# Output-projection bias of the second attention layer moved to a three-part BF16 split, staged in spare YT space and gathered into a three-row operand

A Trainium2 kernel in raw Bass, reviewed for correctness before it was run.

## The reference

~~~python
import numpy as np
import jax
import jax.numpy as jnp
def _softmax(x, axis=-1):
    return jax.nn.softmax(x, axis=axis)
def _gelu(x):
    return jax.nn.gelu(x, approximate=True)
def _silu(x):
    return jax.nn.silu(x)
def _sigmoid(x):
    return jax.nn.sigmoid(x)
def _layernorm(x, axis=-1, eps=1e-05):
    m = jnp.mean(x, axis=axis, keepdims=True)
    v = jnp.var(x, axis=axis, keepdims=True)
    return (x - m) / jnp.sqrt(v + eps)
def _scatter_add(tgt, idx, src, axis=0):
    return tgt.at[idx].add(src)
def _segment_sum(src, seg, n):
    return jax.ops.segment_sum(src, seg, n)
kernel_name = 'mk_recurrent_d2_jaxref_r8_1ba477'
def setup_inputs(seed: int=0):
    np.random.seed(seed)
    _w = jnp.asarray
    def _L0_attn_setup():
        import jax, jax.numpy as jnp
        import numpy as np
        B, L, D, H = (4, 512, 256, 16)
        HD = D // H
        EPS = 1e-09
        def phi(x):
            return jax.nn.elu(x) + 1.0
        key = jax.random.key(seed)
        k1, k2, k3 = jax.random.split(key, 3)
        x = jax.random.normal(k1, (B, L, D), dtype=jnp.float32)
        W_qkv = jax.random.normal(k2, (3 * D, D), dtype=jnp.float32) * D ** (-0.5)
        W_out = jax.random.normal(k3, (D, D), dtype=jnp.float32) * D ** (-0.5)
        return {'x': x, 'W_qkv': W_qkv, 'W_out': W_out}
    _L0_attn_in = _L0_attn_setup()
    def _L0_ffn_setup():
        import jax, jax.numpy as jnp
        import numpy as np
        EPS = 1e-08
        def ternary_quantize(w):
            threshold = 0.7 * jnp.mean(jnp.abs(w), axis=-1, keepdims=True)
            q = jnp.where(w > threshold, 1.0, jnp.where(w < -threshold, -1.0, 0.0)).astype(w.dtype)
            return w + jax.lax.stop_gradient(q - w)
        key = jax.random.key(seed)
        k1, k2, k3 = jax.random.split(key, 3)
        B, S, D_in, D_out = (4, 256, 256, 256)
        x = jax.random.normal(k1, (B, S, D_in), dtype=jnp.float32)
        bound = np.sqrt(6.0 / D_in)
        weight = jax.random.uniform(k2, (D_out, D_in), dtype=jnp.float32, minval=-bound, maxval=bound)
        bias = jax.random.normal(k3, (D_out,), dtype=jnp.float32) * 0.01
        return {'x': x, 'weight': weight, 'bias': bias}
    _L0_ffn_in = _L0_ffn_setup()
    def _L1_attn_setup():
        import jax, jax.numpy as jnp
        import numpy as np
        B, S, D, H = (2, 256, 256, 16)
        HD = D // H
        NEG = jnp.float32(-1000000000.0)
        key = jax.random.key(seed)
        ks = jax.random.split(key, 6)
        slopes = np.array([2 ** (-8.0 * (i + 1) / H) for i in range(H)], dtype=np.float32)
        return {'hidden_states': jax.random.normal(ks[0], (B, S, D), jnp.float32), 'qkv_w': jax.random.normal(ks[1], (3 * D, D), jnp.float32) * (1.0 / np.sqrt(D)), 'qkv_b': jax.random.normal(ks[2], (3 * D,), jnp.float32) * 0.01, 'out_w': jax.random.normal(ks[3], (D, D), jnp.float32) * (1.0 / np.sqrt(D)), 'out_b': jax.random.normal(ks[4], (D,), jnp.float32) * 0.01, 'alibi_slopes': jnp.asarray(slopes)}
    _L1_attn_in = _L1_attn_setup()
    def _L1_ffn_setup():
        import jax, jax.numpy as jnp
        import numpy as np
        NUM_EXPERTS = 8
        TOP_K = 2
        key = jax.random.key(seed)
        ks = jax.random.split(key, 7)
        B, S, H, I, E = (4, 256, 256, 256, NUM_EXPERTS)
        sc = 0.02
        return {'hidden_states': jax.random.normal(ks[0], (B, S, H), dtype=jnp.float32), 'gate_w': jax.random.normal(ks[1], (E, H), dtype=jnp.float32) * sc, 'gate_b': jax.random.normal(ks[2], (E,), dtype=jnp.float32) * sc, 'w1': jax.random.normal(ks[3], (E, 2 * I, H), dtype=jnp.float32) * sc, 'b1': jax.random.normal(ks[4], (E, 2 * I), dtype=jnp.float32) * sc, 'w2': jax.random.normal(ks[5], (E, H, I), dtype=jnp.float32) * sc, 'b2': jax.random.normal(ks[6], (E, H), dtype=jnp.float32) * sc}
    _L1_ffn_in = _L1_ffn_setup()
    _d = {'L0_attn_x': _L0_attn_in['x'], 'L0_attn_W_qkv': _L0_attn_in['W_qkv'], 'L0_attn_W_out': _L0_attn_in['W_out'], 'L0_ffn_weight': _L0_ffn_in['weight'], 'L0_ffn_bias': _L0_ffn_in['bias'], 'L1_attn_qkv_w': _L1_attn_in['qkv_w'], 'L1_attn_qkv_b': _L1_attn_in['qkv_b'], 'L1_attn_out_w': _L1_attn_in['out_w'], 'L1_attn_out_b': _L1_attn_in['out_b'], 'L1_attn_alibi_slopes': _L1_attn_in['alibi_slopes'], 'L1_ffn_gate_w': _L1_ffn_in['gate_w'], 'L1_ffn_gate_b': _L1_ffn_in['gate_b'], 'L1_ffn_w1': _L1_ffn_in['w1'], 'L1_ffn_b1': _L1_ffn_in['b1'], 'L1_ffn_w2': _L1_ffn_in['w2'], 'L1_ffn_b2': _L1_ffn_in['b2']}
    _x0 = _d['L0_attn_x']
    _d['L0_attn_x'] = jax.random.normal(jax.random.fold_in(jax.random.key(seed), 1), (1, 2048, 256), dtype=_x0.dtype)
    del _x0
    return _d
def reference(L0_attn_x, L0_attn_W_qkv, L0_attn_W_out, L0_ffn_weight, L0_ffn_bias, L1_attn_qkv_w, L1_attn_qkv_b, L1_attn_out_w, L1_attn_out_b, L1_attn_alibi_slopes, L1_ffn_gate_w, L1_ffn_gate_b, L1_ffn_w1, L1_ffn_b1, L1_ffn_w2, L1_ffn_b2):
    def _L0_attn_ref(x, W_qkv, W_out):
        import jax, jax.numpy as jnp
        import numpy as np
        B, L, D, H = (4, 512, 256, 16)
        HD = D // H
        EPS = 1e-09
        def phi(x):
            return jax.nn.elu(x) + 1.0
        b, l, d = x.shape
        qkv = x @ W_qkv.T
        q, k, v = jnp.split(qkv, 3, axis=-1)
        q = q.reshape(b, l, H, HD).transpose(0, 2, 1, 3)
        k = k.reshape(b, l, H, HD).transpose(0, 2, 1, 3)
        v = v.reshape(b, l, H, HD).transpose(0, 2, 1, 3)
        q = phi(q)
        k = phi(k)
        kv_cumsum = jnp.cumsum(k * v, axis=2)
        k_cumsum = jnp.cumsum(k, axis=2)
        out = q * kv_cumsum / (q * k_cumsum + EPS)
        out = out.transpose(0, 2, 1, 3).reshape(b, l, d)
        return out @ W_out.T * HD ** (-0.5)
    def _L0_ffn_ref(x, weight, bias):
        import jax, jax.numpy as jnp
        import numpy as np
        EPS = 1e-08
        def ternary_quantize(w):
            threshold = 0.7 * jnp.mean(jnp.abs(w), axis=-1, keepdims=True)
            q = jnp.where(w > threshold, 1.0, jnp.where(w < -threshold, -1.0, 0.0)).astype(w.dtype)
            return w + jax.lax.stop_gradient(q - w)
        q_weight = ternary_quantize(weight)
        return jnp.einsum('bsi,oi->bso', x, q_weight) + bias
    def _L1_attn_ref(hidden_states, qkv_w, qkv_b, out_w, out_b, alibi_slopes):
        import jax, jax.numpy as jnp
        import numpy as np
        B, S, D, H = (2, 256, 256, 16)
        HD = D // H
        NEG = jnp.float32(-1000000000.0)
        b, s, d = hidden_states.shape
        qkv = hidden_states @ qkv_w.T + qkv_b
        q, k, v = jnp.split(qkv, 3, axis=-1)
        q = q.reshape(b, s, H, HD)
        k = k.reshape(b, s, H, HD)
        v = v.reshape(b, s, H, HD)
        scale = 1.0 / np.sqrt(HD)
        scores = jnp.einsum('bqhd,bkhd->bhqk', q, k) * scale
        pos = jnp.arange(s)
        rel = (pos[None, :] - pos[:, None]).astype(jnp.float32)
        bias = alibi_slopes[:, None, None] * rel
        causal = pos[None, :] <= pos[:, None]
        scores = jnp.where(causal[None, None], scores + bias[None], NEG)
        attn = jax.nn.softmax(scores, axis=-1)
        out = jnp.einsum('bhqk,bkhd->bqhd', attn, v).reshape(b, s, d)
        out = out @ out_w.T + out_b
        return out
    def _L1_ffn_ref(hidden_states, gate_w, gate_b, w1, b1, w2, b2):
        import jax, jax.numpy as jnp
        import numpy as np
        NUM_EXPERTS = 8
        TOP_K = 2
        B, S, H = hidden_states.shape
        x = hidden_states.reshape(-1, H)
        logits = x @ gate_w.T + gate_b
        top_vals, top_idx = jax.lax.top_k(logits, TOP_K)
        routing = jax.nn.softmax(top_vals.astype(jnp.float32), axis=-1).astype(x.dtype)
        out = jnp.zeros_like(x)
        E = w1.shape[0]
        for e in range(E):
            h = x @ w1[e].T + b1[e]
            x_glu = h[:, 0::2]
            x_lin = h[:, 1::2]
            y = x_glu * jax.nn.sigmoid(1.702 * x_glu) * (x_lin + 1.0)
            ye = y @ w2[e].T + b2[e]
            we = jnp.sum(routing * (top_idx == e), axis=-1)
            out = out + ye * we[:, None]
        return out.reshape(B, S, H)
    x = L0_attn_x
    xn = _layernorm(x, axis=-1)
    s = _L0_attn_ref(xn, L0_attn_W_qkv, L0_attn_W_out)
    g = _silu(_L0_ffn_ref(xn, L0_ffn_weight, L0_ffn_bias))
    x = x + s * g
    xn = _layernorm(x, axis=-1)
    s = _L1_attn_ref(xn, L1_attn_qkv_w, L1_attn_qkv_b, L1_attn_out_w, L1_attn_out_b, L1_attn_alibi_slopes)
    g = _silu(_L1_ffn_ref(xn, L1_ffn_gate_w, L1_ffn_gate_b, L1_ffn_w1, L1_ffn_b1, L1_ffn_w2, L1_ffn_b2))
    x = x + s * g
    return x
_drawn_inputs = setup_inputs
def setup_inputs(seed=0):
    import zlib
    import numpy as np
    out = dict(_drawn_inputs(seed))
    spreads = {}
    factors = {'L0_ffn_bias': 8.0,
     'L1_attn_qkv_w': 6.798,
     'L1_attn_qkv_b': 8.0,
     'L1_attn_out_w': 6.313,
     'L1_attn_out_b': 200.0,
     'L1_attn_alibi_slopes': 8.0,
     'L1_ffn_gate_w': 7.262,
     'L1_ffn_gate_b': 8.0,
     'L1_ffn_w1': 6.836,
     'L1_ffn_b1': 8.0,
     'L1_ffn_w2': 6.656,
     'L1_ffn_b2': 8.0}
    for name, (base, spread) in spreads.items():
        noise = np.random.default_rng([zlib.crc32(name.encode()), seed]).standard_normal(out[name].shape)
        drawn = base * np.exp(spread * noise) if base else spread * noise
        out[name] = jnp.asarray(drawn.astype(out[name].dtype))
    for name, factor in factors.items():
        out[name] = (out[name] * factor).astype(out[name].dtype)
    return out
~~~

## The kernel before

This version passed the check below.

Parts that the change does not touch are left out, as marked.

~~~python
from contextlib import ExitStack
import concourse.bass as bass
from concourse import mybir
F32, F16, BF16, I32 = mybir.dt.float32, mybir.dt.float16, mybir.dt.bfloat16, mybir.dt.int32
ALU = mybir.AluOpType
ACT = mybir.ActivationFunctionType
AX = mybir.AxisListType
P = 128
S, D = 2048, 256
H, HD = 16, 16
KK = D // P
NT = S // P
CH = 512
NC = S // CH
TC = CH // P
E, I = 8, 256
WS = 16.0
LN_EPS = 1e-5
L0_EPS = 1e-9
POS = 12
LOADS = (((0, 1, 3), (1, 1, 2), (2, 1, 1)), ((0, 3, 1), (0, 2, 1), (0, 1, 1)))
ROWS_A = POS + 6 * HD
ROWS_B = ROWS_A + 3
ROWS8 = POS * H // 2
ORDER = (0, 1, 2, 3)
PAIRS = H // 2
TILES = [2 * TC * (a + 1) for a in ORDER]
OFF = [sum(TILES[:s]) for s in range(NC)]
PER_PAIR = sum(TILES)
TOTAL = PAIRS * PER_PAIR
QUADS = 4
RING = 8
LEAD = 44
LAG = 3
WIDE = 44
SLOTS = 256
BLOCKS = (2 * S + E * (SLOTS - 1)) // SLOTS
FIRST_BLOCK, EVERY = 92, 20
# ... lines 39 to 53 left out
TURN_AT = {chunk_end(m) - 1 + 5: m for m in range(NC * PAIRS)}
HEADS_AT = {chunk_end(m) - 1 + LEAD + 11: m for m in range(NC * PAIRS)}
BLOCK_AT = {FIRST_BLOCK + EVERY * b: b for b in range(BLOCKS)}
DOWN_AT = {n + 18: b for n, b in BLOCK_AT.items()}
FETCH_AT = {n - 20: b for n, b in BLOCK_AT.items()}
STORE_AT = {n + 1: b for n, b in DOWN_AT.items()}
STEPS = TOTAL + LEAD
END_PAIRS = [2 * c + r for c in ORDER for r in range(2)]
MARKED, GAP, PLACED, EXPERTS_KNOWN, SORTED = 3, 8, 21, 24, 28
END_AT = {650: 0, 655: 1, 661: 2, 665: 3, 675: 4, 679: 5}
ADD_AT = {FIRST_BLOCK + EVERY * BLOCKS + 24 + 3 * n: t
          for n, t in enumerate([2 * q + r for q in END_PAIRS for r in range(2)])}
GATHERS = 5
# ... lines 67 to 70 left out
def build(nc, x, w_qkv0, w_out0, w_ffn, b_ffn, w_qkv1, b_qk1, b_v1, w_out1, b_out1, slopes, pos_rows, pick,
          masks, ident, sel, table, gate_w, gate_b, w1, b1, w2, b2, out):
    ctx = ExitStack()
    with ctx:
        def sb(name, shape, dt=F32):
            return ctx.enter_context(nc.sbuf_tensor(name, shape, dt))
        def sem(name):
            return ctx.enter_context(nc.semaphore(name))
        XO = sb("XO", [P, NT, D])
        ACC = sb("ACC", [P, NT, D])
        XT = sb("XT", [P, 2, KK, S], F16)
        W1 = sb("W1", [P, 2, E * 1024], F16)
        W1H, W1L = W1[:, 0, :], W1[:, 1, :]
        WB = sb("WB", [P, 2, 2048])
        VV = sb("VV", [P, NT, D])
        OPS = sb("OPS", [P, 4, 2, S], BF16)
        PR = sb("PR", [P, RING + 1, CH])
        YT = sb("YT", [P, 2, KK, CH])
        U = sb("U", [P, 2, CH])
        VS = sb("VS", [P, 4, NT, HD + 1])
        WO1 = sb("WO1", [P, KK, D])
        POSR = sb("POSR", [ROWS8, 2, S], BF16)
        PICK = sb("PICK", [ROWS8, 2, 4])
        SLB = sb("SLB", [ROWS8, 2])
        SLR = sb("SLR", [ROWS8, 2])
        SLP = sb("SLP", [ROWS8, 3, 2], BF16)
        SCL = sb("SCL", [ROWS8, 2, 2])
        MASK = sb("MASK", [P, 6, P], BF16)
        IDN = sb("IDN", [P, P])
        SEL = sb("SEL", [P, 2 * HD + 2])
        MV = sb("MV", [P, NT, 2])
        BST = sb("BST", [P, TC, 6])
        RSTD = sb("RSTD", [P, NT])
        VEPS = sb("VEPS", [P, NT])
        HALF = sb("HALF", [P, NT])
        ONE1 = sb("ONE1", [1, 2, P])
        ONES = sb("ONES", [P, 1])
        ZERO = sb("ZERO", [P, P], BF16)
        NIL = sb("NIL", [P, 1])
        ONEB = sb("ONEB", [P, CH], BF16)
        NAUGHT = PR[:, RING, :].bitcast(F16)[:, 0:2 * D]
        BROW = sb("BROW", [1, 3 * D + E])
        BQK = sb("BQK", [P, 4])
        CAR = sb("CAR", [P, 4, 1])
        TG = sb("TG", [P, 2, 2, CH])
        PM = sb("PM", [P, 2, 2, TC, NC])
        NM = sb("NM", [P, 2, 2, TC])
        NR = sb("NR", [P, 2, 2, 2, TC])
        NP = sb("NP", [P, 2, 2, 3, TC], BF16)
        MT = sb("MT", [24, 2, P], BF16)
        RC = sb("RC", [P, 2, TC, 2])
        GW = sb("GW", [P, KK, E])
        LG = sb("LG", [P, NT, E])
        TOP = sb("TOP", [P, 4, NT])
        WTS = sb("WTS", [P, 2, NT])
        HOT = sb("HOT", [P, E, NT], BF16)
        SLOT = sb("SLOT", [P, 2, NT], I32)
        EXPERT = sb("EXPERT", [P, 24], I32)
        B1 = sb("B1", [P, E, 2, 2])
        B1S = sb("B1S", [P, E, 3, 2])
        BB = sb("BB", [P, 2, 3, 2])
        ops32 = OPS[:, :, :, :].rearrange("p a b s -> p (a b s)").bitcast(F32)
        EX = ops32[:, 0:2048].rearrange("p (m n) -> p m n", m=4)
        RE = ops32[:, 2048:4096].rearrange("p (m n) -> p m n", m=4)
        PH = ops32[:, 4096:6144].rearrange("p (m n) -> p m n", m=4)
        KV = ops32[:, 6144:7168].rearrange("p (m n) -> p m n", m=2)
        KC = ops32[:, 7168:8192].rearrange("p (m n) -> p m n", m=2)
        pr32 = PR[:, :, :].rearrange("p r n -> p (r n)")
        STG = pr32[:, 2560:4608]
        NUM = pr32[:, 0:1024].rearrange("p (m n) -> p m n", m=2)
        DEN = pr32[:, 1024:2048].rearrange("p (m n) -> p m n", m=2)
        yt32 = YT[:, :, :, :].rearrange("p a b n -> p (a b n)")
        w2flat = WB[:, :, :].rearrange("p b n -> p (b n)")
        XTH, XTL = XT[:, 0], XT[:, 1]
        TH, GT = TG[:, 0], TG[:, 1]
        WQG = 3 * D + E
        WQH = w2flat[:, 0:WQG].bitcast(F16).rearrange("p (k n) -> p k n", k=KK)
        u32 = U[:, :, :].rearrange("p a n -> p (a n)")
        RT = u32[:, 0:512].rearrange("p (a t e) -> p a t e", a=4, t=NT)
        RUN = u32[:, 512:640]
        PLACE = u32[:, 640:768]
        FULL = u32[:, 768:960].rearrange("p (b e) -> p b e", b=24)
        NBLK, UPTO, BASE = u32[:, 960:968], u32[:, 968:976], u32[:, 976:984]
        FSLOT = u32[:, 984:1016].rearrange("p (a t) -> p a t", a=2)
        WQL = w2flat[:, WQG:2 * WQG].bitcast(F16).rearrange("p (k n) -> p k n", k=KK)
        TAB = pr32[:, S + D:S + D + E * NT + 8 + 24 + E * E]
        TQ = YT[:, 0]
        KVC = YT[:, 0]
        XN = ACC
        xt16 = XT[:, :, :, :].rearrange("p a k s -> p (a k s)")
        xt32 = xt16.bitcast(F32)
        YB = xt32[:, 0:1024].rearrange("p (b n) -> p b n", b=2)
        B2B = xt32[:, 3584:4096].rearrange("p (b d) -> p b d", b=2)
        GB = xt32[:, 1024:1024 + 512 * GATHERS].rearrange("p (g a d) -> p g a d", g=GATHERS, a=2)
        W1B = [WB[:, b, 0:1024].bitcast(F16).rearrange("p (j n) -> p j n", j=2) for b in range(2)]
        W2B = [WB[:, b, 1024:1536].rearrange("p (f d) -> p f d", f=KK) for b in range(2)]
        XB = [WB[:, b, 1536:2048].bitcast(F16).rearrange("p (j k n) -> p j k n", j=2, k=KK) for b in range(2)]
        OT0 = YT[:, 1]
        vv32 = VV[:, :, :].rearrange("p a b -> p (a b)")
        W0H = vv32[:, 0:768].bitcast(F16).rearrange("p (k n) -> p k n", k=KK)
        W0L = vv32[:, 768:1536].bitcast(F16).rearrange("p (k n) -> p k n", k=KK)
        FH = vv32[:, 1536:1792].bitcast(F16).rearrange("p (k n) -> p k n", k=KK)
        FL = vv32[:, 1792:2048].bitcast(F16).rearrange("p (k n) -> p k n", k=KK)
        WO0 = vv32[:, 2048:2560].rearrange("p (k n) -> p k n", k=KK)
        WF = vv32[:, 2560:3072].rearrange("p (k n) -> p k n", k=KK)
        QF = vv32[:, 3072:3584].rearrange("p (k n) -> p k n", k=KK)
        NF = vv32[:, 3584:4096].rearrange("p (k n) -> p k n", k=KK)
        RAW = [W1H[:, (E - 2) * 1024:].bitcast(F32), W1L[:, (E - 2) * 1024:].bitcast(F32)]
        STG3 = STG[:, 0:KK * 3 * D].rearrange("p (k n) -> p k n", k=KK)
        RAW_LAST = [STG[:, 0:1024], STG[:, 1024:2048]]
        QP = [part.bitcast(BF16).rearrange("p (m j n) -> p m j n", m=2, j=3)[:, m] for part in
              (w2flat[:, 2 * WQG:2 * WQG + 1536], TG[:, :, :, :].rearrange("p a b n -> p (a b n)")[:, 0:1536])
              for m in range(2)]
        RIVAL = u32[:, 512:768].rearrange("p (t e f) -> p t e f", t=TC, e=E)
        EQUAL = u32[:, 768:1024].rearrange("p (t e f) -> p t e f", t=TC, e=E)
        PROWS = [w2flat[0:ROWS8, 2 * WQG + 1024 * n:2 * WQG + 1024 * n + 1024].bitcast(BF16) for n in range(2)]
        parts = nc.dram_tensor("qk_parts", (2, 3, D, S), BF16, kind="Internal").ap()
        all_rows = nc.dram_tensor("position_rows", (2, ROWS8, 2, S), BF16, kind="Internal").ap()
        x_rows = nc.dram_tensor("x_rows", (SLOTS * BLOCKS, 2 * D), F16, kind="Internal").ap()
        y_rows = nc.dram_tensor("y_rows", (SLOTS * BLOCKS, D), F32, kind="Internal").ap()
        x1_dram = nc.dram_tensor("x1_rows", (P, NT, D), F32, kind="Internal").ap()
        PS = [ctx.enter_context(nc.psum_tensor(f"bank{i}", [P, CH], F32)) for i in range(8)]
        MTP = PS[7][0:6 * TC, 256:256 + P // 2].bitcast(BF16)
        w_in0, cast_in, w_ffn_in, w_out_in, w_q1_in = (
            sem("w_in0"), sem("cast_in"), sem("w_ffn_in"), sem("w_out_in"), sem("w_q1_in"))
        small_in, const_in, table_in, memset_done, w0h = (
            sem("small_in"), sem("const_in"), sem("table_in"), sem("memset_done"), sem("w0h"))
        w0l, ffn_thr, ffn_q, ffn_t, ffn_h = (
            sem("w0l"), sem("ffn_thr"), sem("ffn_q"), sem("ffn_t"), sem("ffn_h"))
# ... lines 200 to 216 left out
        v_copied, lg_copied, gsplit, expd = (
            sem("v_copied"), sem("lg_copied"), sem("gsplit"), sem("expd"))
        b1_prep, slope_part = sem("b1_prep"), sem("slope_part")
        scl, vs_ready, a_scored, a_reduced = (
            sem("scl"), sem("vs_ready"), sem("a_scored"), sem("a_reduced"))
        row_max, max_part, mt_ps, mt_copied, b_scored = (
            sem("row_max"), sem("max_part"), sem("mt_ps"), sem("mt_copied"), sem("b_scored"))
        b_exped, pv_done, u_ready, o_ps, o_rc = (
            sem("b_exped"), sem("pv_done"), sem("u_ready"), sem("o_ps"), sem("o_rc"))
        o_normed, up_ps, glu_done, gate_th, gate_read = (
            sem("o_normed"), sem("up_ps"), sem("glu_done"), sem("gate_th"), sem("gate_read"))
        y_ready, ye_ps, ye_copied, carry, ot_ps = (
            sem("y_ready"), sem("ye_ps"), sem("ye_copied"), sem("carry"), sem("ot_ps"))
        count_ps, sorting, xr_high, xr_low = (
            sem("count_ps"), sem("sorting"), sem("xr_high"), sem("xr_low"))
        rows_made, ranked = sem("rows_made"), sem("ranked")
        rows_kept = [sem("rows_kept0"), sem("rows_kept1")]
        first_in = [sem(f"first_in{c}") for c in range(NC)]
        half_added = sem("half_added")
        rows_zero, x_scattered, y_added = sem("rows_zero"), sem("x_scattered"), sem("y_added")
        block_in = [sem("block_in0"), sem("block_in1")]
        y_stored = [sem("y_stored0"), sem("y_stored1")]
        y_gathered = [sem(f"y_gathered{g}") for g in range(GATHERS)]
        ot_copied, fin_ps, fin_th, fin_a, fin_b = (
            sem("ot_copied"), sem("fin_ps"), sem("fin_th"), sem("fin_a"), sem("fin_b"))
        fin_x, x1_in, out_st = (
            sem("fin_x"), sem("x1_in"), sem("out_st"))
        opa_in = [sem("opa_in0"), sem("opa_in1")]
        parts_out = [sem(f"parts_out{m}") for m in range(4)]
        raw_in = [sem("raw_in0"), sem("raw_in1")]
        last_in = [sem("last_in0"), sem("last_in1")]
# ... lines 248 to 251 left out
        def wait(eng, semaphore, count):
            if not (isinstance(count, int) and count <= 0):
                eng.wait_ge(semaphore, count)
        def raw_of(e):
# ... lines 256 to 265 left out
        def _(sp):
# ... lines 267 to 320 left out
                                src = src.broadcast_to([times_of, HD, CH])
                            sp.dma_start(OPS[row:row + rows, h, side, cols], src).then_inc(first_in[c], 16)
                            row += rows
            sp.wait_ge(rows_kept[0], 32)
            sp.wait_ge(rows_kept[1], 32)
            for c in range(NC):
                cols = slice(CH * c, CH * c + CH)
                for m in range(4):
                    side, half = m // 2, m % 2
                    sp.wait_ge(qk_p2, 4 * c + m + 1)
                    sp.dma_start(parts[side, :, half * P:half * P + P, cols].rearrange("j f t -> f j t"),
                                 QP[m]).then_inc(parts_out[m], 16)
                if c:
                    first_load(c - 1)
            first_load(NC - 1)
            sp.wait_ge(memset_done, 11)
            for h in range(4):
                sp.dma_start(OPS[ROWS_A:ROWS_B, h, 1, :].rearrange("j (q t) -> j q t", q=NC),
                             ONEB[0:3, :].unsqueeze(1).broadcast_to([3, NC, CH])).then_inc(ones_in, 16)
            for m in range(4):
                sp.wait_ge(parts_out[m], 16 * NC)
            sp.wait_ge(x_scattered, 16 * 2 * NT)
            load(2)
            load(3)
            def fetch_block(b):
                par = b % 2
                if b >= 2:
                    sp.wait_ge(ye_copied, b - 1)
                if b == 0:
                    sp.wait_ge(sorting, EXPERTS_KNOWN)
                    sp.wait_ge(x_scattered, 16 * 2 * NT)
# ... lines 352 to 365 left out
            for n in range(STEPS):
# ... lines 367 to 370 left out
                p, rest = divmod(n - LEAD - 1, PER_PAIR)
                if rest == 0 and 1 <= p < PAIRS - 1:
                    sp.wait_ge(b_scored, PER_PAIR * p)
                    load(2 * p + 2)
                if rest == 8 and 1 <= p < PAIRS - 1:
                    load(2 * p + 3)
            sp.wait_ge(b_scored, TOTAL - PER_PAIR)
# ... lines 378 to 385 left out
        def _(pool):
# ... lines 387 to 389 left out
            pool.memset(HALF[:, :], -0.5).then_inc(memset_done, 1)
            pool.memset(ONE1[:, 0, :], 1.0).then_inc(memset_done, 1)
            pool.memset(ONE1[:, 1, :], WS).then_inc(memset_done, 1)
            pool.memset(ZERO[:, :], 0.0).then_inc(memset_done, 1)
            pool.memset(ONEB[:, :], 1.0).then_inc(memset_done, 1)
            pool.memset(NAUGHT[:, :], 0.0).then_inc(memset_done, 1)
            pool.memset(NIL[:, :], 0.0).then_inc(memset_done, 1)
# ... lines 397 to 434 left out
            def low_parts(q):
                for e in (2 * q, 2 * q + 1):
                    pool.wait_ge(w1h_done, e + 1)
                    pool.tensor_tensor(W1L[:, 1024 * e:1024 * e + 1024], raw_of(e), W1H[:, 1024 * e:1024 * e + 1024],
                                       ALU.subtract).then_inc(w1l_done, 1)
            front(0)
            scale(0)
# ... lines 442 to 452 left out
            def maxima(m):
# ... lines 454 to 456 left out
                pool.wait_ge(max_part, 5 * m + 1)
                pool.tensor_tensor(NR[:, par, 0, :, :], NM[:, par, :, :], NP[:, par, :, 0, :], ALU.subtract).then_inc(max_part, 1)
                pool.wait_ge(max_part, 5 * m + 2)
                pool.tensor_tensor(NP[:, par, :, 1, :], NR[:, par, 0, :, :], nought, ALU.add).then_inc(max_part, 1)
                pool.wait_ge(max_part, 5 * m + 3)
                pool.tensor_tensor(NR[:, par, 1, :, :], NR[:, par, 0, :, :], NP[:, par, :, 1, :], ALU.subtract).then_inc(max_part, 1)
                pool.wait_ge(max_part, 5 * m + 4)
                pool.tensor_tensor(NP[:, par, :, 2, :], NR[:, par, 1, :, :], nought, ALU.add).then_inc(max_part, 1)
# ... lines 465 to 521 left out
        def _(act):
# ... lines 523 to 526 left out
            act.dma_start(WO0[:, :, :], w_out0).then_inc(w_out_in, 16)
            act.dma_start(BROW[0:1, 0:D], b_ffn).then_inc(small_in, 16)
            act.dma_start(BROW[0:1, 2 * D:3 * D], b_v1).then_inc(small_in, 16)
            act.dma_start(BROW[0:1, D:2 * D], b_out1).then_inc(small_in, 16)
            act.dma_start(BROW[0:1, 3 * D:], gate_b).then_inc(small_in, 16)
            act.dma_start(GW[:, :, :], gate_w).then_inc(small_in, 16)
            act.dma_start(BQK[:, :], b_qk1).then_inc(small_in, 16)
            act.dma_start(WO1[:, :, :], w_out1).then_inc(small_in, 16)
            act.dma_start(B1[:, :, :, :], b1).then_inc(small_in, 16)
            act.dma_start(SLB[:, :], slopes).then_inc(small_in, 16)
            act.dma_start(PICK[:, :, :], pick).then_inc(small_in, 16)
            act.wait_ge(w_in0, 16)
            act.activation(W0H[:, :, :].rearrange("p k n -> p (k n)"), STG[:, 0:1536], ACT.Copy, scale=WS).then_inc(w0h, 1)
# ... lines 540 to 578 left out
            for c in range(NC - 1):
                front(c + 1)
                if c == 0:
                    act.wait_ge(w_q1_in, 16)
                    act.activation(WQH[:, :, 0:3 * D], STG3, ACT.Copy, scale=WS).then_inc(wq1h, 1)
                    act.wait_ge(small_in, 16 * 10)
                    act.activation(WQH[:, :, 3 * D:], GW[:, :, :], ACT.Copy, scale=WS).then_inc(wq1h, 1)
                high_parts(c)
# ... lines 587 to 711 left out
        def _(dve):
# ... lines 713 to 722 left out
            def norm_apply(c, k0):
# ... lines 724 to 726 left out
                for t in range(TC):
                    dve.tensor_scalar(XN[:, TC * c + t, :],
                                      XO[:, ds(TC * c + t, 1), :].rearrange("p a d -> p (a d)"),
                                      MV[:, ds(TC * c + t, 1), 0:1].rearrange("p a d -> p (a d)"),
                                      RSTD[:, ds(TC * c + t, 1)], ALU.subtract, ALU.mult).then_inc(xn, 1)
            def low(c, k0):
                for k in range(KK):
                    wait(dve, xth, k0 + KK * c + k + 1)
                    dve.tensor_tensor(XTL[:, k, ds(CH * c, CH)], PS[k][:, :], XTH[:, k, ds(CH * c, CH)],
                                      ALU.subtract).then_inc(xtl, 1)
            for c in range(NC):
                dve.wait_ge(x_in[c], 16)
                norm_stats(c, 0)
                if c == 0:
                    norm_apply(0, 0)
                    dve.wait_ge(w0h, 1)
                    dve.scalar_tensor_tensor(W0L[:, :, :].rearrange("p k n -> p (k n)"), STG[:, 0:1536], WS,
                                             W0H[:, :, :].rearrange("p k n -> p (k n)"),
                                             ALU.mult, ALU.subtract).then_inc(w0l, 1)
                    low(0, 0)
                    dve.wait_ge(w_ffn_in, 16)
# ... lines 748 to 758 left out
                    for k in range(KK):
                        dve.scalar_tensor_tensor(QF[:, k, :], WF[:, k, :], TOP[:, 1, k:k + 1], NF[:, k, :],
                                                 ALU.is_gt, ALU.subtract).then_inc(ffn_q, 1)
                    dve.wait_ge(ffn_q, 4)
                    dve.tensor_tensor(QF[:, :, :], QF[:, :, :], WF[:, :, :], ALU.subtract).then_inc(ffn_q, 1)
                    dve.wait_ge(ffn_q, 5)
                    dve.tensor_tensor(QF[:, :, :], WF[:, :, :], QF[:, :, :], ALU.add).then_inc(ffn_q, 1)
            dve.wait_ge(memset_done, 11)
            def ternary_low():
                for k in range(KK):
                    dve.wait_ge(ffn_h, k + 1)
                    dve.tensor_tensor(FL[:, k, :], PS[6 + k][:, 0:D], FH[:, k, :], ALU.subtract).then_inc(ffn_split, 1)
            def split_next_weights():
                dve.wait_ge(wq1h, 2)
                dve.scalar_tensor_tensor(WQL[:, :, 0:3 * D], STG3, WS, WQH[:, :, 0:3 * D], ALU.mult, ALU.subtract).then_inc(wq1l, 1)
                dve.wait_ge(small_in, 16 * 10)
                dve.scalar_tensor_tensor(WQL[:, :, 3 * D:], GW[:, :, :], WS, WQH[:, :, 3 * D:], ALU.mult, ALU.subtract).then_inc(wq1l, 1)
                dve.tensor_scalar(BQK[:, 0:2], BQK[:, 0:2], HD ** -0.5, None, ALU.mult).then_inc(gsplit, 1)
            def front(c, more):
# ... lines 778 to 832 left out
            def prepare():
                dve.wait_ge(small_in, 16 * 10)
                dve.tensor_copy(SLP[:, 0, :], SLB[:, :]).then_inc(slope_part, 1)
                dve.wait_ge(slope_part, 1)
                dve.tensor_tensor(SLR[:, :], SLB[:, :], SLP[:, 0, :], ALU.subtract).then_inc(slope_part, 1)
                dve.wait_ge(slope_part, 2)
                dve.tensor_copy(SLP[:, 1, :], SLR[:, :]).then_inc(slope_part, 1)
                dve.wait_ge(slope_part, 3)
                dve.tensor_tensor(SLR[:, :], SLR[:, :], SLP[:, 1, :], ALU.subtract).then_inc(slope_part, 1)
                dve.wait_ge(slope_part, 4)
                dve.tensor_copy(SLP[:, 2, :], SLR[:, :]).then_inc(slope_part, 1)
# ... lines 844 to 847 left out
                for j in (1, 2):
                    for side in range(2):
                        dve.wait_ge(scl, 2 * j)
                        dve.scalar_tensor_tensor(SCL[:, side, :], SLP[:, j, :], PICK[:, side, j:j + 1], SCL[:, side, :],
                                                 ALU.mult, ALU.add).then_inc(scl, 1)
            front(0, True)
            for c in range(NC):
                if c + 1 < NC:
                    front(c + 1, c + 2 < NC)
                if c == NC - 1:
                    gated(c - 1)
                    norm_apply(0, NC)
                back(c)
                gate(c)
                if c:
                    next_stats(c - 1)
            low(0, KK * NC)
            gated(NC - 1)
            next_stats(NC - 1)
            def scale_biases():
                dve.tensor_scalar(B1S[:, :, 0, :], B1[:, :, 0, :], WS, None, ALU.mult).then_inc(b1_prep, 1)
                dve.tensor_scalar(B1S[:, :, 2, :], B1[:, :, 0, :], 0.851, None, ALU.mult).then_inc(b1_prep, 1)
                dve.tensor_scalar(B1S[:, :, 1, :], B1[:, :, 1, :], 1.0, WS, ALU.add, ALU.mult).then_inc(b1_prep, 1)
            RANK, TMP, FIRST, SECOND = RT[:, 0], RT[:, 1], RT[:, 2], RT[:, 3]
            def rank(c, k):
                tiles = slice(TC * c, TC * c + TC)
                own = LG[:, tiles, :].unsqueeze(3).broadcast_to([P, TC, E, E])
                other = LG[:, tiles, :].unsqueeze(2).broadcast_to([P, TC, E, E])
                lower = TAB[:, E * NT + 32:].rearrange("p (e f) -> p e f", e=E).unsqueeze(1).broadcast_to([P, TC, E, E])
                if c == 0 and k == 0:
                    dve.wait_ge(table_in, 16)
                if k == 0:
                    dve.wait_ge(lg_copied, TC * c + TC)
                wait(dve, ranked, 5 * c + k)
                if k == 0:
                    ins = dve.tensor_tensor(RIVAL, other, own, ALU.is_gt)
                elif k == 1:
                    ins = dve.tensor_tensor(EQUAL, other, own, ALU.is_equal)
                elif k == 2:
# ... lines 887 to 890 left out
                    ins = dve.tensor_reduce(RANK[:, tiles, :], RIVAL, AX.X, ALU.add)
                ins.then_inc(ranked, 1)
            def rows_low(c):
                for r in range(2):
                    dve.wait_ge(xr_high, 2 * c + r + 1)
                    dve.tensor_tensor(XT[:, r, :, CH * c + D:CH * c + 2 * D], XN[:, TC * c + 2 * r:TC * c + 2 * r + 2, :],
                                      XT[:, r, :, CH * c:CH * c + D], ALU.subtract).then_inc(xr_low, 1)
            norm_apply(1, NC)
            for c in range(NC):
                if c + 1 < NC:
                    low(c + 1, KK * NC)
                if c + 2 < NC:
                    norm_apply(c + 2, NC)
                if c == 0:
                    scale_biases()
                elif c + 1 < NC:
                    rows_low(c - 1)
                if c:
                    for k in range(5):
                        rank(c - 1, k)
            for k in range(5):
                rank(NC - 1, k)
            def glu(b, f):
                half = slice(SLOTS * f, SLOTS * f + SLOTS)
                dve.wait_ge(gate_read, 2 * b + f + 1)
                dve.wait_ge(gate_th, 2 * b + f + 1)
                dve.scalar_tensor_tensor(GT[:, b % 2, half], TH[:, b % 2, half], 1.0, GT[:, b % 2, half],
                                         ALU.add, ALU.mult).then_inc(glu_done, 1)
            def linear(b, f):
                half = slice(SLOTS * f, SLOTS * f + SLOTS)
                dve.wait_ge(glu_done, 2 * b + f + 1)
                dve.scalar_tensor_tensor(YT[:, b % 2, f, 0:SLOTS], PS[5][:, SLOTS:2 * SLOTS], BB[:, b % 2, 1, f:f + 1],
                                         GT[:, b % 2, half], ALU.add, ALU.mult).then_inc(y_ready, 1)
            def expert_out(b):
                dve.wait_ge(ye_ps, b + 1)
                if b == 0:
                    dve.wait_ge(x_scattered, 16 * 2 * NT)
                if b >= 2:
                    dve.wait_ge(y_stored[b % 2], 16 * (b // 2))
                dve.scalar_tensor_tensor(YB[:, b % 2, :].rearrange("p (q d) -> p q d", d=D),
                                         B2B[:, b % 2:b % 2 + 1, :].broadcast_to([P, 2, D]), 2 * WS ** 2,
                                         PS[7][:, :].rearrange("p (q d) -> p q d", d=D), ALU.mult, ALU.add).then_inc(ye_copied, 1)
            def add_experts(n):
                t = ADD_AT[n]
                place = list(ADD_AT).index(n)
                dve.wait_ge(y_gathered[place % GATHERS], 32 * (place // GATHERS + 1))
                dve.tensor_scalar(ACC[:, t, :], GB[:, place % GATHERS, 0, :], WTS[:, 0, t:t + 1], None, ALU.mult)\
# ... lines 938 to 946 left out
            def sort(k):
# ... lines 948 to 961 left out
                elif k == 7:
                    ins = dve.tensor_tensor(TOP[:, 2, :], TOP[:, 1, :], TOP[:, 0, :], ALU.subtract)
                elif k == 8:
                    dve.wait_ge(count_ps, 1)
                    ins = dve.tensor_tensor_scan(RUN, TAB[:, 0:E * NT], PS[6][:, P:2 * P], 0.0, ALU.mult, ALU.add)
                elif k == 9:
                    ins = dve.tensor_tensor(PLACE, RUN, PS[6][:, P:2 * P], ALU.subtract)
                elif k == 10:
                    ins = dve.tensor_tensor(over, run3[:, :, NT - 1:NT].broadcast_to([P, E, 8]),
# ... lines 971 to 975 left out
                elif k == 13:
                    ins = dve.tensor_tensor(BASE, UPTO, NBLK, ALU.subtract)
                elif k == 14:
                    ins = dve.tensor_tensor(PLACE, PLACE, PS[6][:, 0:P], ALU.add)
# ... lines 980 to 1079 left out
        def _(pe):
            mm = pe.matmul
            def transposes(c, k0):
                pe.wait_ge(xn, TC * (k0 + c) + TC)
                for k in range(KK):
# ... lines 1085 to 1088 left out
                    last.then_inc(xt_ps, 1)
            def pairs(out, weight, data, weight_first, last=True, first=True):
                for k in range(KK):
                    for j, (wp, dp) in enumerate(((0, 0), (1, 0), (0, 1))):
# ... lines 1093 to 1100 left out
            def front(c):
                wait(pe, xth, KK * c + KK)
                wait(pe, xtl, KK * c + KK)
                for t, m in enumerate((2, 3, 4, 5, 0, 1)):
# ... lines 1105 to 1111 left out
                    pairs(PS[2 + t % 4][:, :], [lambda k: W0H[:, k, cols], lambda k: W0L[:, k, cols]],
                          x_cols(c), True).then_inc(proj, 1)
            def back(c):
                for r in range(2):
# ... lines 1116 to 1144 left out
            for c in range(NC - 1):
                front(c + 1)
                if c == 0:
                    pe.wait_ge(small_in, 16 * 10)
                    pe.wait_ge(ffn_split, 2)
                    pe.wait_ge(w_out_in, 16)
# ... lines 1151 to 1155 left out
            def project_values(c, tiles):
                cols = slice(2 * D, 3 * D + E)
                for t in tiles:
# ... lines 1159 to 1165 left out
                    pairs(bank, [lambda k: WQH[:, k, cols], lambda k: WQL[:, k, cols]], x_tile(c, t), False,
                          first=False).then_inc(v_ps, 1)
            def count_tokens():
                pe.wait_ge(sorting, MARKED)
# ... lines 1170 to 1172 left out
                mm(PS[6][:, 0:P], MASK[:, 3, :], marks, start=True, stop=True)
                mm(PS[6][:, P:2 * P], ONEB[:, 0:P], marks, start=True, stop=True).then_inc(count_ps, 1)
            pe.wait_ge(wq1l, 2)
            pe.wait_ge(cast_in, 32)
            pe.wait_ge(relus, 4 * NC)
            for c in range(NC):
# ... lines 1179 to 1182 left out
                for m in range(4):
                    wait(pe, qk_p2, 4 * c - 3 + m)
                    cols = slice(P * m, P * m + P)
                    pairs(PS[2 + m][:, :], [lambda k: WQH[:, k, cols], lambda k: WQL[:, k, cols]],
                          x_cols(c), True).then_inc(qk_ps, 1)
                if c + 1 < NC:
                    transposes(c + 1, NC)
# ... lines 1190 to 1212 left out
            def down(b):
                pe.wait_ge(y_ready, 2 * b + 2)
                for q in range(2):
                    for f in range(KK):
                        last = mm(PS[7][:, D * q:D * q + D], YT[:, b % 2, f, P * q:P * q + P], W2B[b % 2][:, f, :],
                                  start=f == 0, stop=f == KK - 1)
                last.then_inc(ye_ps, 1)
            pe.wait_ge(qk_p2, 4 * NC)
            def score_a(tile):
                p, c, j, xq, gg = place_a(tile)
                h, a = 2 * p + j, ORDER[c]
                width = CH if gg < a else P * (xq + 1)
                if p == 0 and tile == OFF[c]:
                    pe.wait_ge(first_in[c], 16 * 14)
                if tile % PER_PAIR == 0:
# ... lines 1228 to 1234 left out
                bank = PS[tile % 4] if tile < WIDE else PS[(0, 1, 6)[tile % 3]]
                last = mm(bank[:, 0:width], OPS[0:ROWS_A, h % 4, 0, P * (TC * a + xq):P * (TC * a + xq) + P],
                          OPS[0:ROWS_A, h % 4, 1, CH * gg:CH * gg + width], start=True, stop=gg < a)
                if gg == a:
                    last = mm(bank[:, P * xq:P * xq + P], MASK[:, 0, :], MASK[:, 2, :], start=False, stop=True)
                last.then_inc(a_scored, 1)
            def score_b(tile):
# ... lines 1242 to 1252 left out
                bank = PS[2 + tile % 2]
                last = mm(bank[:, off:CH], OPS[0:ROWS_B, h % 4, 1, P * k:P * k + P],
                          OPS[0:ROWS_B, h % 4, 0, CH * b + off:CH * b + CH], start=True, stop=k < TC * b)
                if k >= TC * b:
                    last = mm(bank[:, off:off + P], MASK[:, 1, :], MASK[:, 2, :], start=False, stop=True)
                last.then_inc(b_scored, 1)
            def values(first):
# ... lines 1260 to 1262 left out
                if k0 == 0:
# ... lines 1264 to 1266 left out
                    if b == 0:
                        zeros = CH if m == 0 else P
                        mm(PS[4][:, 0:zeros], ZERO[:, :], ONEB[:, 0:zeros], start=True, stop=True, skip_group_check=True)
                pe.wait_ge(b_exped, first + QUADS)
                for n in range(QUADS):
                    j, k = n // 2, k0 + n % 2
                    off = P * max(0, k - TC * b)
                    last = mm(PS[4][32 * n:32 * n + HD + 1, off:CH], VS[:, (2 * p + j) % 4, k, :],
                              PR[:, (first + n) % RING, off:CH], start=b > 0 and k0 == 0, stop=k0 == TC * b + 2,
                              skip_group_check=True, tile_position=(0, 32 * n))
                last.then_inc(pv_done, 1)
            def turn_maxima(m):
                pe.wait_ge(max_part, 5 * m + 5)
                pe.transpose(MTP, NP[:, m % 2, :, :, :].rearrange("p j i q -> p (j i q)"), MASK[:, 2, :]).then_inc(mt_ps, 1)
            def heads_out(m):
                pe.wait_ge(u_ready, m + 1)
                for q in range(TC):
                    wide = 2 * HD + 2
                    last = mm(PS[7][:, wide * q:wide * q + wide], U[:, m % 2, P * q:P * q + P], SEL[:, :],
                              start=True, stop=True)
                last.then_inc(o_ps, 1)
            def end_turn(n):
                pe.wait_ge(o_normed, NC * (PAIRS - 1) + n // 2 + 1)
                if n == 0:
                    pe.wait_ge(y_ready, 2 * BLOCKS)
                    pe.wait_ge(gate_read, 2 * BLOCKS)
                    pe.wait_ge(a_reduced, TOTAL)
                wait(pe, ot_copied, n - 1)
                for k in range(KK):
                    for t in range(2):
                        last = pe.transpose(end_banks(n)[0][:, P * (2 * k + t):P * (2 * k + t) + P],
                                            XO[:, 2 * END_PAIRS[n] + t, P * k:P * k + P], IDN[:, :])
                last.then_inc(ot_ps, 1)
            def end_project(n):
                wait(pe, fin_b, n - 1)
                pe.wait_ge(ot_copied, n + 1)
                for t in range(2):
                    o = end_banks(n)[1][:, D * t:D * t + D]
                    mm(o, ONE1[0:1, 0, :], BROW[0:1, D:2 * D], start=True, stop=False)
                    for k in range(KK):
                        last = mm(o, TQ[:, n % 2, P * (2 * k + t):P * (2 * k + t) + P], WO1[:, k, :],
                                  start=False, stop=k == KK - 1)
                last.then_inc(fin_ps, 1)
            pe.wait_ge(cast_in, 32)
            for n in range(STEPS):
                if n < TOTAL:
                    score_a(n)
                if n == LEAD:
                    pe.wait_ge(w1l_done, E)
                    pe.wait_ge(xr_low, NT // 2)
                if n >= LEAD:
                    tile = n - LEAD
                    score_b(tile)
                    if tile >= LAG and (tile - LAG) % QUADS == QUADS - 1:
                        values(tile - LAG - QUADS + 1)
                for use in [use for use in BANK7 if use[0] == n]:
# ... lines 1323 to 1350 left out
def _shape_constants():
# ... lines 1352 to 1377 left out
    pos_rows, pick = np.tile(pos_rows, (H // 2, 1, 1)), np.tile(pick, (H // 2, 1, 1))
    return table, pos_rows.astype(np.float32), pick, masks.astype(np.float32), np.eye(P, dtype=np.float32), sel
def kernel(L0_attn_x, L0_attn_W_qkv, L0_attn_W_out, L0_ffn_weight, L0_ffn_bias, L1_attn_qkv_w, L1_attn_qkv_b,
# ... lines 1381 to 1400 left out
    for name, v in arrays.items():
        v = np.ascontiguousarray(v)
        feed["in_" + name] = v
        ins[name] = nc.dram_tensor("in_" + name, v.shape, mybir.dt.from_np(v.dtype), kind="ExternalInput").ap()
    out = nc.dram_tensor("out_rows", (1, S, D), F32, kind="ExternalOutput").ap()
# ... lines 1406 to 1408 left out
~~~

## The change

The output bias of the second attention layer was added to each final projection by a one-row FP32 matmul. This version splits the bias once, on the vector engine, into three BF16 parts whose sum keeps FP32 accuracy. SP gathers the parts onto three partitions of a small tile `BO`. Each final projection then opens with one cheap BF16 matmul of contraction 3 against a block of ones, and the split is staged in YT while that buffer is idle between the first layer and the experts.

~~~diff
--- before.py
+++ after.py
@@ -110,8 +110,9 @@
         ONEB = sb("ONEB", [P, CH], BF16)
         NAUGHT = PR[:, RING, :].bitcast(F16)[:, 0:2 * D]
         BROW = sb("BROW", [1, 3 * D + E])
         BQK = sb("BQK", [P, 4])
+        BO = sb("BO", [3, D], BF16)
         CAR = sb("CAR", [P, 4, 1])
         TG = sb("TG", [P, 2, 2, CH])
         PM = sb("PM", [P, 2, 2, TC, NC])
         NM = sb("NM", [P, 2, 2, TC])
@@ -180,8 +181,10 @@
         RAW_LAST = [STG[:, 0:1024], STG[:, 1024:2048]]
         QP = [part.bitcast(BF16).rearrange("p (m j n) -> p m j n", m=2, j=3)[:, m] for part in
               (w2flat[:, 2 * WQG:2 * WQG + 1536], TG[:, :, :, :].rearrange("p a b n -> p (a b n)")[:, 0:1536])
               for m in range(2)]
+        BOR = yt32[0:1, 0:2 * D].rearrange("p (j n) -> p j n", j=2)
+        BOP = yt32[0:1, 2 * D:2 * D + 3 * D // 2].bitcast(BF16).rearrange("p (j n) -> p j n", j=3)
         RIVAL = u32[:, 512:768].rearrange("p (t e f) -> p t e f", t=TC, e=E)
         EQUAL = u32[:, 768:1024].rearrange("p (t e f) -> p t e f", t=TC, e=E)
         PROWS = [w2flat[0:ROWS8, 2 * WQG + 1024 * n:2 * WQG + 1024 * n + 1024].bitcast(BF16) for n in range(2)]
         parts = nc.dram_tensor("qk_parts", (2, 3, D, S), BF16, kind="Internal").ap()
@@ -228,8 +231,9 @@
         y_ready, ye_ps, ye_copied, carry, ot_ps = (
             sem("y_ready"), sem("ye_ps"), sem("ye_copied"), sem("carry"), sem("ot_ps"))
         count_ps, sorting, xr_high, xr_low = (
             sem("count_ps"), sem("sorting"), sem("xr_high"), sem("xr_low"))
+        bias_part, bias_in = sem("bias_part"), sem("bias_in")
         rows_made, ranked = sem("rows_made"), sem("ranked")
         rows_kept = [sem("rows_kept0"), sem("rows_kept1")]
         first_in = [sem(f"first_in{c}") for c in range(NC)]
         half_added = sem("half_added")
@@ -332,8 +336,11 @@
                                  QP[m]).then_inc(parts_out[m], 16)
                 if c:
                     first_load(c - 1)
             first_load(NC - 1)
+            sp.wait_ge(bias_part, 5)
+            for j in range(3):
+                sp.dma_start(BO[j:j + 1, :], BOP[0:1, j, :]).then_inc(bias_in, 16)
             sp.wait_ge(memset_done, 11)
             for h in range(4):
                 sp.dma_start(OPS[ROWS_A:ROWS_B, h, 1, :].rearrange("j (q t) -> j q t", q=NC),
                              ONEB[0:3, :].unsqueeze(1).broadcast_to([3, NC, CH])).then_inc(ones_in, 16)
@@ -867,8 +874,19 @@
             def scale_biases():
                 dve.tensor_scalar(B1S[:, :, 0, :], B1[:, :, 0, :], WS, None, ALU.mult).then_inc(b1_prep, 1)
                 dve.tensor_scalar(B1S[:, :, 2, :], B1[:, :, 0, :], 0.851, None, ALU.mult).then_inc(b1_prep, 1)
                 dve.tensor_scalar(B1S[:, :, 1, :], B1[:, :, 1, :], 1.0, WS, ALU.add, ALU.mult).then_inc(b1_prep, 1)
+            def split_out_bias():
+                dve.wait_ge(small_in, 16 * 10)
+                dve.tensor_copy(BOP[:, 0, :], BROW[0:1, D:2 * D]).then_inc(bias_part, 1)
+                dve.wait_ge(bias_part, 1)
+                dve.tensor_tensor(BOR[:, 0, :], BROW[0:1, D:2 * D], BOP[:, 0, :], ALU.subtract).then_inc(bias_part, 1)
+                dve.wait_ge(bias_part, 2)
+                dve.tensor_copy(BOP[:, 1, :], BOR[:, 0, :]).then_inc(bias_part, 1)
+                dve.wait_ge(bias_part, 3)
+                dve.tensor_tensor(BOR[:, 1, :], BOR[:, 0, :], BOP[:, 1, :], ALU.subtract).then_inc(bias_part, 1)
+                dve.wait_ge(bias_part, 4)
+                dve.tensor_copy(BOP[:, 2, :], BOR[:, 1, :]).then_inc(bias_part, 1)
             RANK, TMP, FIRST, SECOND = RT[:, 0], RT[:, 1], RT[:, 2], RT[:, 3]
             def rank(c, k):
                 tiles = slice(TC * c, TC * c + TC)
                 own = LG[:, tiles, :].unsqueeze(3).broadcast_to([P, TC, E, E])
@@ -902,8 +920,9 @@
                 if c + 2 < NC:
                     norm_apply(c + 2, NC)
                 if c == 0:
                     scale_biases()
+                    split_out_bias()
                 elif c + 1 < NC:
                     rows_low(c - 1)
                 if c:
                     for k in range(5):
@@ -918,8 +937,10 @@
                                          ALU.add, ALU.mult).then_inc(glu_done, 1)
             def linear(b, f):
                 half = slice(SLOTS * f, SLOTS * f + SLOTS)
                 dve.wait_ge(glu_done, 2 * b + f + 1)
+                if b == 0 and f == 0:
+                    dve.wait_ge(bias_in, 16 * 3)
                 dve.scalar_tensor_tensor(YT[:, b % 2, f, 0:SLOTS], PS[5][:, SLOTS:2 * SLOTS], BB[:, b % 2, 1, f:f + 1],
                                          GT[:, b % 2, half], ALU.add, ALU.mult).then_inc(y_ready, 1)
             def expert_out(b):
                 dve.wait_ge(ye_ps, b + 1)
@@ -1299,11 +1320,13 @@
                 last.then_inc(ot_ps, 1)
             def end_project(n):
                 wait(pe, fin_b, n - 1)
                 pe.wait_ge(ot_copied, n + 1)
+                if n == 0:
+                    pe.wait_ge(bias_in, 16 * 3)
                 for t in range(2):
                     o = end_banks(n)[1][:, D * t:D * t + D]
-                    mm(o, ONE1[0:1, 0, :], BROW[0:1, D:2 * D], start=True, stop=False)
+                    mm(o, ONEB[0:3, 0:P], BO[0:3, :], start=True, stop=False)
                     for k in range(KK):
                         last = mm(o, TQ[:, n % 2, P * (2 * k + t):P * (2 * k + t) + P], WO1[:, k, :],
                                   start=False, stop=k == KK - 1)
                 last.then_inc(fin_ps, 1)
~~~

## The check

The check is the build for the chip, then a run in the instruction-level simulator with its race detector on. The run must end, and the outputs must be finite and agree with the reference within bounds. The ways it can end:

A. it passes
B. a data race: two accesses to the same memory (SBUF, PSUM or DRAM) that nothing orders, a PSUM bank conflict among them
C. a semaphore race: a wait that different increments can meet, or an increment or clear that is not ordered with a wait and can change what the wait sees
D. deadlock or hang: instructions wait on each other for ever, whether the build finds the cycle, the simulator stops, or the run times out
E. NaN or inf turns up in an output or on the way
F. wrong values: finite, but they differ from the reference by more than the check allows
G. a read of memory that was never written or still holds another tile's data, or an access out of bounds
H. the build refuses the kernel: no space, an operand or instruction that the hardware rules do not allow, or a check of the builder such as low-precision accumulation
I. the chip stops the program with an error

## The review, before the run

**YT staging is the main risk.** `BOR` is `yt32[0:1, 0:512]` and `BOP` is `yt32[0:1, 512:896]`. Both lie in partition 0 of `YT[:, 0]`, which is also `KVC`, `TQ` and the experts' even-block buffer. `OT0` is `YT[:, 1]`, words 1024 and up, so it does not overlap.

- Before the staging: the vector engine splits in the second layer's `c == 0` trip, after `gated(NC - 1)`. That consumes PE results projected from the first layer's attention output, which is derived from `KVC`. The earlier uses are therefore behind a semaphore chain. Whether a read of `KVC`'s last column for a carry after the last chunk is behind it too is open, since those lines are not shown.
- After the staging: the first visible writer is `linear(0, 0)`, into words 0:256, then `linear(0, 1)`, into 512:768. The new `dve.wait_ge(bias_in, 16 * 3)` precedes both. SP issues the three DMAs only after `bias_part` reaches 5, so 48 also covers every read of `BOR`.
- `TQ` is written from the PE turns. `end_turn(0)` waits `y_ready` 2·BLOCKS, which follows that same vector wait, so the DMA reads of words 768:896 are covered as well.
- `yt32` existed before this change, and any other use of it would be in lines not shown. The obvious suspect is a residual buffer for the q/k split. PE reuses `PS[2 + m]` only after `qk_p2`, which suggests that the residuals stay in PSUM until the last part. The shown vector trips do not do this split. This is inference, and it is the place that deserves the least trust.

**Semaphore counts.**
- `bias_part` receives five increments, all from the vector engine. Each op from the second to the fifth waits for the previous one, with counts 1 to 4. SP waits for 5, so no other increment can satisfy a wait early.
- `bias_in` receives 3 × 16 and both waiters ask for 48. A partial count from DMAs in flight cannot pass, and nothing clears it.
- `small_in` still has ten DMAs (four into `BROW`, then GW, BQK, WO1, B1, SLB and PICK), matching `16 * 10`.

**Deadlock.** The split depends only on `small_in` and on itself. SP reaches `wait_ge(bias_part, 5)` after `first_load(NC - 1)`, which needs q/k work and nothing from the experts. It issues the bias DMAs before its `x_scattered` wait. The vector wait in `linear` and the PE wait in `end_project(0)` come later, so no cycle appears.

**`BO` and the matmul.**
- All three rows are written, one DMA each, with 256 BF16 elements on both sides and no cast, which SP may issue.
- PE waits for 48 before the first read, and nothing rewrites `BO`.
- `ONEB[0:3, 0:P]` and `BO[0:3, :]` are both BF16 and start at partition 0. The output is [128, 256], half a bank.
- `start=True` still opens the group and the FP32 matmuls add to it. `project_values` appears to mix dtypes in a group in the same way, through `first=False`.
- `ONEB` is already a PE operand in `count_tokens`.

**Views and dtypes.** 2·D + 3·D/2 = 896, and 384 words make 768 BF16 values, or 3 × 256. Slicing, then bitcast, then rearrange follows existing patterns. The copy and subtract steps match the ones for `SLP` and `SLR`.

**Space.** The visible SBUF tensors come to 212,012 bytes per partition before the change, and `BO` adds 512. With 32-byte padding, about 212 bytes, the total is near 212,736. The Trainium skill's SBUF page gives about 208 KiB usable, which is 212,992. It fits with roughly 256 bytes left; a coarser alignment would overflow.

**Numerics.** Three BF16 parts hold about 24 significant bits, multiplied by exact ones and summed in FP32. The loss is negligible for a bias of magnitude about 2.

Chances: A 0.77, B 0.08, C 0.01, D 0.02, E 0.01, F 0.03, G 0.01, H 0.06, I 0.01.

Forecast: A

## The result

The version passed the check. It also gave the right result on a Trainium2 chip.

## An earlier try

An earlier version of this change was refused by the build:

~~~text
AssertionError: ran out of SBUF while allocating tensor TG (dt.float32[128, 2, 2, 512]); need 8192B, have 7664B (base=221680, top=229344)
  line 1427, in kernel: build(nc, out=out, **ins)
  line 118, in build: TG = sb("TG", [P, 2, 2, CH])
  line 76, in sb: return ctx.enter_context(nc.sbuf_tensor(name, shape, dt))
~~~

From that version to this one:

~~~diff
--- before.py
+++ after.py
@@ -106,20 +106,18 @@
         ONE1 = sb("ONE1", [1, 2, P])
         ONES = sb("ONES", [P, 1])
         ZERO = sb("ZERO", [P, P], BF16)
         NIL = sb("NIL", [P, 1])
         ONEB = sb("ONEB", [P, CH], BF16)
         NAUGHT = PR[:, RING, :].bitcast(F16)[:, 0:2 * D]
         BROW = sb("BROW", [1, 3 * D + E])
         BQK = sb("BQK", [P, 4])
         BO = sb("BO", [3, D], BF16)
-        BOP = sb("BOP", [1, 3, D], BF16)
-        BOR = sb("BOR", [1, 2, D])
         CAR = sb("CAR", [P, 4, 1])
         TG = sb("TG", [P, 2, 2, CH])
         PM = sb("PM", [P, 2, 2, TC, NC])
         NM = sb("NM", [P, 2, 2, TC])
         NR = sb("NR", [P, 2, 2, 2, TC])
         NP = sb("NP", [P, 2, 2, 3, TC], BF16)
         MT = sb("MT", [24, 2, P], BF16)
         RC = sb("RC", [P, 2, TC, 2])
         GW = sb("GW", [P, KK, E])
@@ -178,18 +176,20 @@
         WF = vv32[:, 2560:3072].rearrange("p (k n) -> p k n", k=KK)
         QF = vv32[:, 3072:3584].rearrange("p (k n) -> p k n", k=KK)
         NF = vv32[:, 3584:4096].rearrange("p (k n) -> p k n", k=KK)
         RAW = [W1H[:, (E - 2) * 1024:].bitcast(F32), W1L[:, (E - 2) * 1024:].bitcast(F32)]
         STG3 = STG[:, 0:KK * 3 * D].rearrange("p (k n) -> p k n", k=KK)
         RAW_LAST = [STG[:, 0:1024], STG[:, 1024:2048]]
         QP = [part.bitcast(BF16).rearrange("p (m j n) -> p m j n", m=2, j=3)[:, m] for part in
               (w2flat[:, 2 * WQG:2 * WQG + 1536], TG[:, :, :, :].rearrange("p a b n -> p (a b n)")[:, 0:1536])
               for m in range(2)]
+        BOR = yt32[0:1, 0:2 * D].rearrange("p (j n) -> p j n", j=2)
+        BOP = yt32[0:1, 2 * D:2 * D + 3 * D // 2].bitcast(BF16).rearrange("p (j n) -> p j n", j=3)
         RIVAL = u32[:, 512:768].rearrange("p (t e f) -> p t e f", t=TC, e=E)
         EQUAL = u32[:, 768:1024].rearrange("p (t e f) -> p t e f", t=TC, e=E)
         PROWS = [w2flat[0:ROWS8, 2 * WQG + 1024 * n:2 * WQG + 1024 * n + 1024].bitcast(BF16) for n in range(2)]
         parts = nc.dram_tensor("qk_parts", (2, 3, D, S), BF16, kind="Internal").ap()
         all_rows = nc.dram_tensor("position_rows", (2, ROWS8, 2, S), BF16, kind="Internal").ap()
         x_rows = nc.dram_tensor("x_rows", (SLOTS * BLOCKS, 2 * D), F16, kind="Internal").ap()
         y_rows = nc.dram_tensor("y_rows", (SLOTS * BLOCKS, D), F32, kind="Internal").ap()
         x1_dram = nc.dram_tensor("x1_rows", (P, NT, D), F32, kind="Internal").ap()
         PS = [ctx.enter_context(nc.psum_tensor(f"bank{i}", [P, CH], F32)) for i in range(8)]
@@ -932,18 +932,20 @@
             def glu(b, f):
                 half = slice(SLOTS * f, SLOTS * f + SLOTS)
                 dve.wait_ge(gate_read, 2 * b + f + 1)
                 dve.wait_ge(gate_th, 2 * b + f + 1)
                 dve.scalar_tensor_tensor(GT[:, b % 2, half], TH[:, b % 2, half], 1.0, GT[:, b % 2, half],
                                          ALU.add, ALU.mult).then_inc(glu_done, 1)
             def linear(b, f):
                 half = slice(SLOTS * f, SLOTS * f + SLOTS)
                 dve.wait_ge(glu_done, 2 * b + f + 1)
+                if b == 0 and f == 0:
+                    dve.wait_ge(bias_in, 16 * 3)
                 dve.scalar_tensor_tensor(YT[:, b % 2, f, 0:SLOTS], PS[5][:, SLOTS:2 * SLOTS], BB[:, b % 2, 1, f:f + 1],
                                          GT[:, b % 2, half], ALU.add, ALU.mult).then_inc(y_ready, 1)
             def expert_out(b):
                 dve.wait_ge(ye_ps, b + 1)
                 if b == 0:
                     dve.wait_ge(x_scattered, 16 * 2 * NT)
                 if b >= 2:
                     dve.wait_ge(y_stored[b % 2], 16 * (b // 2))
                 dve.scalar_tensor_tensor(YB[:, b % 2, :].rearrange("p (q d) -> p q d", d=D),
~~~

## Which parts matter

Each of these was run through the same check:

- the change without its part at lines 922 to 1305 (from `dve.scalar_tensor_tensor(YT[:, b % 2, f, 0:SLOTS], PS[5][:, SLOTS:2 * `) of the kernel before: passed the check

## Why

**SBUF space was the tightest limit, and the earlier try decides it.** That version declared `BOP` and `BOR` as tensors of their own. The build refused it at `TG`: "need 8192B, have 7664B (base=221680, top=229344)".

The two tensors cost 1536 + 2048 = 3584 bytes per partition, although each uses only partition 0. Without them the base at `TG` is 218096, and with its start rounded up to 32 bytes `TG` ends at 226304. The tensors from `PM` to `BB` add 2928, which ends at 229232. By this count 112 bytes remain below the top. Keeping either staging tensor would still overflow.

**Staging in YT.** `BOR` is words 0:512 and `BOP` words 512:896 of partition 0. Both lie inside `YT[:, 0]`, and `OT0 = YT[:, 1]` starts at word 1024. The views share bytes with `KVC`, `TQ` and the experts' even blocks.
- The split runs after `gated(NC - 1)` in the vector engine's order.
- The full run passed with the race detector on, so no earlier use was reported as conflicting. The lines with most of those uses are left out.

**The wait in `linear`.** `dve.wait_ge(bias_in, 16 * 3)` makes the write into words 512:768 follow the DMAs' reads of `BOP`. The run without the part at lines 922 to 1305 dropped this wait, the wait in `end_project` and the new matmul together. It passed.
- The check therefore did not need the vector wait. The split and the DMAs were still there, and no race was reported.
- Why it passed is not settled. Another chain, in lines not shown, may order the accesses, or the detector may accept the order in which SP issues the DMAs.
- That run says nothing about the PE wait, because it removed the reader of `BO` as well.

**`BO` before its read.** Three one-row DMAs fill rows 0 to 2 and raise `bias_in` by 48 in all. PE waits for 48 ahead of `mm(o, ONEB[0:3, 0:P], BO[0:3, :], start=True, stop=False)`. The vector wait also reaches PE by way of `y_ready`, since `end_turn(0)` waits for 2·BLOCKS. With both waits gone and the matmul kept, no line shown would keep PE from reading unwritten or partly landed rows; not run.

**The split chain.** Each of the second to fifth operations waits for its predecessor, with counts 1 to 4. SP waits for 5. The Trainium skill's VectorE page says that the drain between operations does not make a same-engine read after a write safe, so these waits matter. Dropping one was not run. SP issues the DMAs before its wait on `x_scattered`, and apart from its place in the vector engine's order the split needs only `small_in`. The run ended, so no cycle formed.

**Numerics.** Three BF16 parts carry about 24 bits, and the ones are exact. The outputs agreed with the reference. Whether one or two parts would also have passed is not run.

## On a chip

The version also gave the right result on a Trainium2 chip, so the BF16 opening of an FP32 accumulation group and the DMA gather held there in that run. The skill's DMA page says that completion is not FIFO per issuing engine. A simulator pass without the wait in `linear` therefore does not show that dropping it is safe on the chip, and no chip run of that form is shown.

## The review in hindsight

The forecast was right. What decided it was the buffer walk: exact word ranges of `BOR` and `BOP`, then the next writer of each range, then the semaphore count that covers the DMA reads. It also said openly that its view of any hidden uses of `yt32` rested on inference.

One point was looser than it looked. The space count took its limit from "about 208 KiB usable" and concluded "roughly 256 bytes left". The builder's own figures from the earlier try, which came only with the result, give 112 by the same tensor list. The conclusion stood, with less than half the stated margin.

The review also offered the new wait in `linear` as what closes the hazard after the staging. The reduced run passed without it, so the check did not depend on it. The review's reading of the wait as a sound guarantee is still right, because it is the only shown line that directly ties the DMAs' completion to the vector write.

## What to carry to other kernels

A small tensor on one partition costs its free size on all 128, so in a nearly full SBUF, count the whole list before adding scratch. When scratch moves into a buffer that is idle for a while, write down its exact word range, then find every engine's last use before and first write after, and tie any DMA that reads it to those writes by its full completion count. A pass with such a wait removed shows only that the check did not need it.
